# Six-pass graph network over 6250 nodes and 106250 edges

A Trainium2 kernel in raw Bass, and a series of changes to it. Each change is traced through the code, then its result is given.

The kernel alternates edge passes with node phases. An edge pass runs 26 iterations of eight 512-edge slots: GpSimd gathers source rows, the tensor engine transposes and multiplies, the scalar engine empties PSUM and stores rows, and the vector engine works between them. Passes with an entry in `ROOTS` also push two 128-row root tiles per iteration through `root_in`, `ps_root_t`, `root_t`, `ps_root` and `root_all`. A node phase walks ten groups of 640 rows with `over_groups`, each engine working on group `g`, `g - 1` or `g - 2`, mostly in buffers chosen by parity. Every order between engines comes from semaphore waits; the counts of the node phases run on from phase to phase through `NodePhase.start` and `after`.

## The inputs

The reference program's inputs, by name, type and shape:

~~~text
x: float32 [6250, 96]
src: int32 [106250]
dst: int32 [106250]
edge_attr_17: float32 [106250, 17]
edge_attr_32: float32 [106250, 32]
L0_gnn_W1: float32 [96, 17]
L0_gnn_b1: float32 [96]
L0_gnn_W2: float32 [96, 96]
L0_gnn_b2: float32 [96]
L0_gnn_Ws: float32 [96, 96]
L0_gnn_bs: float32 [96]
L0_gnn_Wn: float32 [96, 96]
L0_gnn_bn: float32 [96]
L1_gnn_W1: float32 [96, 96]
L1_gnn_b1: float32 [96]
L1_gnn_W2: float32 [96, 96]
L1_gnn_b2: float32 [96]
L1_gnn_gn1_w: float32 [96]
L1_gnn_gn1_b: float32 [96]
L1_gnn_gn1_a: float32 [96]
L1_gnn_gn2_w: float32 [96]
L1_gnn_gn2_b: float32 [96]
L1_gnn_gn2_a: float32 [96]
L2_gnn_W1_msg: float32 [96, 96]
L2_gnn_W1_edge: float32 [32, 96]
L2_gnn_W1_root: float32 [96, 96]
L2_gnn_b1: float32 [96]
L2_gnn_W2_msg: float32 [96, 96]
L2_gnn_W2_edge: float32 [32, 96]
L2_gnn_W2_root: float32 [96, 96]
L2_gnn_b2: float32 [96]
L3_gnn_W_lin: float32 [96, 96]
L3_gnn_b_lin: float32 [96]
L3_gnn_W_root: float32 [96, 96]
L3_gnn_b_root: float32 [96]
~~~

## The kernel

This version passes the check below. Parts that the changes do not touch are left out, as marked.

~~~python
import concourse.bass as bass
from concourse import mybir
from contextlib import ExitStack
P = 128
D = 96
N = 6250
E = 106250
ED0, ED2 = 17, 32
EPS = 1e-5
TILE = 128
TPC = 4
CHUNK = TILE * TPC
SLOTS = 8
BUFS = 4
ROUNDS = SLOTS // BUFS
CPH = 2
HALVES = SLOTS // CPH
HALF = CHUNK * CPH
STEP = CHUNK * SLOTS
ITERS = -(-E // STEP)
EP = ITERS * STEP
GT = 5
GROUP = GT * P
PAIRS = -(-N // (2 * GROUP))
GROUPS = 2 * PAIRS
NP = GROUPS * GROUP
NT = GROUPS * GT
BLK = 256
NBLK = EP // BLK
SEARCHES = ROUNDS * ITERS
assert SEARCHES >= NT
ROOT_SLOTS = 2
NT_ROOM = ROOT_SLOTS * ITERS
assert NT_ROOM >= NT and SLOTS == 4 * ROOT_SLOTS
COLS = EP // P
PARTS = 3
# ... lines 37 to 40 left out
AHEAD = 2
FILTER, SUM, MAX = "filter", "sum", "max"
PASSES = [FILTER, SUM, SUM, MAX, MAX, SUM]
(M_W2_0, M_WS_0, M_WN_0, M_W1_1, M_W2_1, M_MSG1, M_ROOT1, M_MSG2, M_ROOT2, M_LIN, M_ROOT3) = range(11)
MATS = 11
(C_B1_0, C_B2_0, C_B_1, C_B_2, C_W_1, C_W_2, C_G_1, C_G_2, C_A_1, C_A_2) = range(10)
NCOL = 10
BF16_MAX = 3.3895313892515355e38
def at_least(engine, semaphore, value):
    if isinstance(value, int) and value <= 0:
        return
    engine.wait_ge(semaphore, value)
def settle(engine, tally):
    engine.sem_inc(tally, 1)
def before(i, k, lag):
    return i - (lag > k), (k - lag) % SLOTS
def within(g):
    return not isinstance(g, int) or 0 <= g < GROUPS
def over_groups(engine, step):
    for g in range(2):
        step(g, 0, g)
    with engine.Fori(1, PAIRS - 1) as j:
        for h in range(2):
            step(2 * j + h, j, h)
    for g in range(GROUPS - 2, GROUPS + 2):
        step(g, g // 2, g % 2)
def earlier(j, h, lag):
    return (j - 1 if lag > h else j) if lag < 2 else j - 1, (h - lag) % 2
def build(nc, x, mats, cols, edge_w, part_of, eye, node_ids, src_idx, dst_shifted, blk_first, ea17, ea32, out):
    f32, bf16, i32 = mybir.dt.float32, mybir.dt.bfloat16, mybir.dt.int32
    ALU, ACT, AX = mybir.AluOpType, mybir.ActivationFunctionType, mybir.AxisListType
    with ExitStack() as ctx:
        def sb(name, shape, dt=f32):
            return ctx.enter_context(nc.sbuf_tensor(name, shape, dt))
        def sem(name):
            return ctx.enter_context(nc.semaphore(name))
        def dram(name, shape, dt=f32):
            return nc.dram_tensor(name, shape, dt, kind="Internal").ap()
# ... lines 79 to 103 left out
        eps_sb = sb("eps_sb", [P, 1])
        def mat(m):
            return mats_sb[:, m * D:(m + 1) * D]
        def col(c):
            return cols_sb[:, c:c + 1]
# ... lines 109 to 175 left out
        (G_AMEAN, G_DIFF, G_VAR, G_STD, G_RSTD, G_SCALE, G_PROD, G_SHIFT) = range(8)
        def gcol(c):
            return gn[:, c:c + 1]
        bank = [ctx.enter_context(nc.psum_tensor(f"bank{b}", [P, 512], f32)) for b in range(8)]
# ... lines 180 to 190 left out
        TCUT = [(0, 4), (4, GT)]
# ... lines 192 to 236 left out
        s_rows_out = [sem(f"s_rows_out{k}") for k in range(BUFS)]
        s_tally_sp, s_tally_pool, s_tally_act, s_tally_dve = (sem(f"s_tally_{e}") for e in ("sp", "pool", "act", "dve"))
        GN_STEPS = 9
        pair = {name: [sem(f"n_{name}{h}") for h in range(2)] for name in ("fetched", "new_out", "tab_out")}
        step = {name: sem("n_" + name) for name in (
            "masked", "agg_tr", "agg_ev", "z", "pre", "u", "y", "bn", "mv", "std",
            "rstd", "shift", "new", "new_tr", "new_ev", "tab", "tab_ev", "conv", "conv_ev", "conv_bn", "gn", "relu")}
        counts = {}
        class NodePhase:
            def __init__(self, conv=None, wn=None, finish=False, act=None, norm=False, out=None, table=None,
                         tmat=None, tscale=False, rest=None, keep=None, keep_step=None, scale=None, chain=(None,), made=None):
                self.conv, self.wn, self.finish, self.act, self.norm = conv, wn, finish, act, norm
                self.out, self.table, self.tmat, self.tscale, self.rest, self.scale = out, table, tmat, tscale, rest, scale
                self.has_pre, self.has_u = "pre" in chain, "u" in chain
                self.opening, self.closing = chain[0], chain[-1]
                self.made = made
                self.keep, self.keep_step = keep, keep_step
                self.fetches = not finish
                self.masks = conv is not None or wn is not None
                by_conv, by_mask = GROUPS * (conv is not None), GROUPS * self.masks
                by_norm, by_table, rows_made = GROUPS * norm, GROUPS * (tmat is not None), out is not None
                adds = {
                    "fetched": PAIRS * self.fetches,
                    "new_out": PAIRS * rows_made, "tab_out": PAIRS * (table is not None),
                    "masked": by_mask, "agg_tr": by_mask, "agg_ev": by_mask,
                    "z": GROUPS * (finish or wn is not None), "pre": GROUPS * self.has_pre, "u": GROUPS * self.has_u,
                    "y": by_norm, "bn": by_norm, "mv": by_norm, "std": by_norm, "rstd": by_norm, "shift": by_norm,
                    "new": by_norm, "new_tr": by_table, "new_ev": by_table, "tab": by_table, "tab_ev": by_table,
                    "conv": by_conv, "conv_ev": by_conv, "conv_bn": by_conv, "gn": GN_STEPS * (conv is not None),
                    "relu": GROUPS * finish,
                }
                self.start = {name: counts.get(name, 0) for name in adds}
                for name, n in adds.items():
                    counts[name] = self.start[name] + n
            def after(self, name, n):
                return self.start[name] + n
        n0 = NodePhase(wn=M_WN_0, act="relu", norm=True, rest=rows_a, keep=rows_b, keep_step="new", out=x1,
                       chain=("pre", "y"), made="new")
        n1 = NodePhase(conv=(M_W1_1, C_B_1, C_W_1, C_G_1, C_A_1))
        f1 = NodePhase(finish=True, rest=rows_b, keep=rows_a, keep_step="u", out=h1, chain=("u",), made="u")
        n2 = NodePhase(conv=(M_W2_1, C_B_2, C_W_2, C_G_2, C_A_2))
        f2 = NodePhase(finish=True, norm=True, rest=rows_a, keep=rows_b, keep_step="y", table=t3, tmat=M_MSG1,
                       chain=("y",), made="new")
        n3 = NodePhase(act="leaky", keep=rows_a, keep_step="u", table=t4, tmat=M_MSG2, chain=("pre", "u"), made="u")
        n4 = NodePhase(act="leaky", norm=True, rest=rows_b, keep=rows_b, keep_step="y", table=t5, tmat=M_LIN, tscale=True,
                       chain=("pre", "u", "y"), made="new")
        n5 = NodePhase(act="relu", norm=True, rest=rows_b, keep=rows_a, keep_step="new", out=out, scale=mask_dinv,
                       chain=("pre", "y"), made="new")
        PHASES = [[n0], [n1, f1], [n2, f2], [n3], [n4], [n5]]
        ROOTS = [(rows_a, M_WS_0, False), None, None, (rows_b, M_ROOT1, True), (rows_a, M_ROOT2, False), (rows_b, M_ROOT3, True)]
        def root_start(q):
            return NT_ROOM * sum(r is not None for r in ROOTS[:q])
        def group_rows(table, g):
            return table[bass.ds(g * GROUP, GROUP), :].rearrange("(p t) d -> p t d", p=P)
        block = ctx.enter_context(nc.Block())
        @block.sync
        def _(sp):
            def edge_pass(q, kind):
                flag_row = cap_row if kind == MAX else keep_row
                def load_idx(i, h):
                    sp.dma_start(idx[h][:], src_idx[bass.ds((i - q * ITERS) * HALVES + h, 1), :, :]
                                 .rearrange("a p c -> (a p) c")).then_inc(s_idx[h], 16)
                def load_edges(i, h):
                    if kind == FILTER:
                        at = 0
                        for n in (PARTS, 2, 1):
                            sp.dma_start(edge_in[h][at:at + n * ED0, :],
                                         parts0[bass.ds(i, 1), 0:n, :, h * HALF:(h + 1) * HALF]
                                         .rearrange("a n f e -> (a n f) e")).then_inc(s_edge[h], 16)
                            at += n * ED0
                    if kind == MAX:
                        sp.dma_start(edge_in[h][0:STACK2, :],
                                     parts2[bass.ds(i - q * ITERS, 1), :, :, h * HALF:(h + 1) * HALF]
                                     .rearrange("a n f e -> (a n f) e")).then_inc(s_edge[h], 16)
                def load_raw0(i, b):
                    sp.dma_start(raw0[b][:], ea17[bass.ds(i, 1), :].rearrange("a (p c) -> (a p) c", p=P)).then_inc(s_raw0, 16)
                def store_parts0(i, b):
                    sp.wait_ge(s_split0, i + 1)
                    settle(sp, s_tally_sp)
                    sp.dma_start(parts0[bass.ds(i, 1)].rearrange("a n f e -> (a n f e)").rearrange("(n p c) -> p n c", n=PARTS, p=P),
                                 split0[b][:]).then_inc(s_parts_out0, 16)
                def load_raw2(i):
                    sp.dma_start(raw2[:], ea32[bass.ds(i, 1), :].rearrange("a (p c) -> (a p) c", p=P)).then_inc(s_raw2, 16)
                def store_parts2(i):
                    sp.wait_ge(s_split2, i + 1)
                    settle(sp, s_tally_sp)
                    sp.dma_start(parts2[bass.ds(i, 1)].rearrange("a n f e -> (a n f e)").rearrange("(n p c) -> p n c", n=PARTS, p=P),
                                 split2[:]).then_inc(s_parts_out2, 16)
                def load_flags(i, h):
                    e0 = ((i - q * ITERS) * HALVES + h) * HALF
                    sp.dma_start(flags[h][:], flag_row[:, bass.ds(e0, HALF)].to_broadcast([D, HALF])).then_inc(s_flags[h], 16)
                def load_half(i, h):
                    load_idx_behind(i, h)
                    at_least(sp, s_scan, (i - 1) * SLOTS + (h + 1) * CPH)
                    settle(sp, s_tally_sp)
                    load_edges(i, h)
                    load_flags(i, h)
                def load_idx_behind(i, h):
                    i, h = (i, h + 1) if h + 1 < HALVES else (i + 1, 0)
                    for k in range(h * CPH, (h + 1) * CPH):
                        at_least(sp, s_gath[k], 16 * TPC * i)
                    settle(sp, s_tally_sp)
                    load_idx(i, h)
# ... lines 340 to 387 left out
            def counts_shifted():
                sp.dma_start(cnt_row[:, 0:1], zero_sb[:]).then_inc(s_cnt_out, 16)
                sp.wait_ge(s_cnt, 1)
                sp.dma_start(cnt_row[0, 1:1 + NP].rearrange("(g p t) -> p g t", p=P, t=GT),
                             cnt[:].rearrange("p (g t) -> p g t", t=GT)).then_inc(s_cnt_out, 16)
                sp.wait_ge(s_cnt_out, 32)
                sp.dma_start(cnt_prev[:].rearrange("p (g t) -> p g t", t=GT),
                             cnt_row[0, 0:NP].rearrange("(g p t) -> p g t", p=P, t=GT)).then_inc(s_prev_in, 16)
            def node_phase(ph):
                def one(g, j, h):
                    if ph.out is not None and within(g - 1):
                        _, b = earlier(j, h, 1)
                        sp.wait_ge(step[ph.made], ph.after(ph.made, g))
                        settle(sp, s_tally_sp)
                        sp.dma_start(group_rows(ph.out, g - 1),
                                     ph.keep[:, bass.ds((g - 1) * GT, GT), :].rearrange("p t d -> p (t d)")
                                     ).then_inc(pair["new_out"][b], 16)
                    if ph.table is not None and within(g - 2):
                        sp.wait_ge(step["tab_ev"], ph.after("tab_ev", g - 1))
                        sp.dma_start(group_rows(ph.table, g - 2), tab[h][:]).then_inc(pair["tab_out"][h], 16)
                over_groups(sp, one)
                for h in range(2):
                    if ph.out is not None:
                        sp.wait_ge(pair["new_out"][h], 16 * ph.after("new_out", PAIRS))
                    if ph.table is not None:
                        sp.wait_ge(pair["tab_out"][h], 16 * ph.after("tab_out", PAIRS))
# ... lines 414 to 423 left out
                def gather_chunk(i, k):
                    h = k // CPH
                    pool.wait_ge(s_idx[h], 16 * i + 16)
                    at_least(pool, s_xt, (i - 1) * SLOTS + k + 1)
                    settle(pool, s_tally_pool)
                    for j in range(TPC):
                        c = (k % CPH) * TPC + j
                        pool.indirect_dma_start(rows[k][:, j * D:(j + 1) * D], None, tables[q],
                                                bass.IndirectOffsetOnAxis(ap=idx[h][:, c:c + 1], axis=0)).then_inc(s_gath[k], 16)
                def gather_block(t, m):
                    pool.wait_ge(s_blk_idx, t + 1)
                    at_least(pool, s_in_blk, t - 1)
                    settle(pool, s_tally_pool)
                    pool.indirect_dma_start(blk_row[m][:], None, dst_f.rearrange("(b c) a -> b (c a)", c=BLK),
                                            bass.IndirectOffsetOnAxis(ap=blk_i[m][:], axis=0)).then_inc(s_blk_in[m], 16)
                def iteration(i):
                    for k in range(SLOTS):
                        gather_chunk(i, k)
                        if q == 0 and k % BUFS == BUFS - 1:
                            if isinstance(i, int):
                                pool.wait_ge(s_flag_out, 48)
                            gather_block(i * ROUNDS + k // BUFS, k // BUFS)
# ... lines 446 to 469 left out
        def _(pe):
            def edge_pass(q, kind):
                def hidden(i, k):
                    n, h = i * SLOTS + k, k // CPH
                    lo = (k % CPH) * CHUNK
                    pe.wait_ge(s_edge[h], 16 * PARTS * (i + 1))
                    at_least(pe, s_relu, n)
                    nc.tensor.matmul(ps_hid[0:D, :], w_stack[:], edge_in[h][:, lo:lo + CHUNK],
                                     start=True, stop=True).then_inc(s_hid, 1)
                def filters(i, k):
                    n, b = i * SLOTS + k, k % 2
                    pe.wait_ge(s_relu, n + 1)
                    at_least(pe, s_msg, n - 1)
                    for j in range(TPC):
                        m = nc.tensor.matmul(ps_w[b][:, j * D:(j + 1) * D], hid[b][:, j::TPC], mat(M_W2_0), start=True, stop=True)
                    m.then_inc(s_w, 1)
                def forward(i, k):
# ... lines 487 to 494 left out
                    if kind == MAX:
                        pe.wait_ge(s_edge[h], 16 * (i + 1))
                        for part in range(PARTS):
                            n_rows = (PARTS - part) * ED2
                            nc.tensor.matmul(ps_x[b][0:D, :], w_parts[0:n_rows, part, (q - 2) * D:(q - 1) * D],
                                             edge_in[h][0:n_rows, lo:lo + CHUNK], start=(part == 0), stop=False)
                        for j in range(TPC):
                            m = nc.tensor.matmul(ps_x[b][0:D, j::TPC], source[:, j * D:(j + 1) * D], eye_sb[:],
                                                 start=False, stop=(j == TPC - 1))
                    else:
                        for j in range(TPC):
                            m = nc.tensor.transpose(ps_x[b][0:D, j::TPC], source[:, j * D:(j + 1) * D], eye_sb[:])
                    m.then_inc(s_xt, 1)
                def backward(i, k):
                    n, b = i * SLOTS + k, k % 2
                    pe.wait_ge(s_scan, n + 1)
                    at_least(pe, s_evac, n - 1)
                    for j in range(TPC):
                        m = nc.tensor.transpose(ps_back[b][:, j * D:(j + 1) * D], scan[k % BUFS][:, j::TPC], eye_sb[0:D, 0:D])
                    m.then_inc(s_back, 1)
                def root_step(i, k):
                    m, at = k // 4, k % 4
                    n = root_start(q) + ROOT_SLOTS * (i - q * ITERS) + m
                    if at == 1:
                        pe.wait_ge(s_root_in, n + 1)
                        at_least(pe, s_root_out, n)
                        nc.tensor.transpose(ps_root_t, root_in[:], eye_sb[:]).then_inc(s_root_tr, 1)
                    if at == 3:
                        pe.wait_ge(s_root_ev, n + 1)
                        nc.tensor.matmul(ps_root, root_t[:], mat(ROOTS[q][1]), start=True, stop=True).then_inc(s_root, 1)
                def chunk(i, k, behind):
                    if kind == FILTER:
                        hidden(i, k)
                        if behind >= 1:
                            filters(*before(i, k, 1))
                        if behind >= 2:
                            forward(*before(i, k, 2))
                        if behind >= 3:
                            backward(*before(i, k, 3))
                    else:
                        forward(i, k)
                        if behind >= 1:
                            backward(*before(i, k, 1))
                    if ROOTS[q] is not None:
# ... lines 539 to 552 left out
            def transpose_tiles(dst, src, semaphore):
                for b, (a, e) in enumerate(TCUT):
                    for t in range(a, e):
                        m = nc.tensor.transpose(dst[b][0:D, (t - a) * P:(t - a + 1) * P], src[:, t, :], eye_sb[:])
                m.then_inc(semaphore, 1)
            def conv_phase(ph):
                def one(g, j, h):
                    if within(g):
                        pe.wait_ge(step["masked"], ph.after("masked", g + 1))
                        at_least(pe, step["agg_ev"], ph.after("agg_ev", g))
                        transpose_tiles(ps_t, aggm[h], step["agg_tr"])
                    if within(g - 1):
                        _, b = earlier(j, h, 1)
                        pe.wait_ge(step["agg_ev"], ph.after("agg_ev", g))
                        at_least(pe, step["conv_ev"], ph.after("conv_ev", g - 1))
                        for c in range(2):
                            m = nc.tensor.matmul(ps_c[c][0:D, 0:GROUP // 2], mat(ph.conv[0])[0:D, :],
                                                 agg_t[b][0:D, c * GROUP // 2:(c + 1) * GROUP // 2], start=True, stop=True)
                        m.then_inc(step["conv"], 1)
                over_groups(pe, one)
            def node_phase(ph):
                def one(g, j, h):
                    _, b = earlier(j, h, 1)
                    if ph.tmat is not None and within(g - 2):
                        pe.wait_ge(step[ph.made], ph.after(ph.made, g - 1))
                        at_least(pe, step["new_ev"], ph.after("new_ev", g - 2))
                        transpose_tiles(ps_t2, new[h], step["new_tr"])
                    if ph.wn is not None and within(g):
                        pe.wait_ge(step["masked"], ph.after("masked", g + 1))
                        at_least(pe, step["agg_ev"], ph.after("agg_ev", g))
                        transpose_tiles(ps_t, aggm[h], step["agg_tr"])
                    if (ph.finish or ph.wn is not None) and within(g - 1):
                        at_least(pe, step[ph.opening], ph.after(ph.opening, g - 2))
                        if ph.finish:
                            pe.wait_ge(step["relu"], ph.after("relu", g))
                            for t in range(GT):
                                m = nc.tensor.transpose(ps_z[b][:, t * D:(t + 1) * D], relu_t[b][:, t::GT], eye_sb[0:D, 0:D])
                        else:
                            pe.wait_ge(step["agg_ev"], ph.after("agg_ev", g))
                            for t in range(GT):
                                m = nc.tensor.matmul(ps_z[b][:, t * D:(t + 1) * D], agg_t[b][:, t * P:(t + 1) * P], mat(ph.wn),
                                                     start=True, stop=True)
                        m.then_inc(step["z"], 1)
                    if ph.tmat is not None and within(g - 2):
                        pe.wait_ge(step["new_ev"], ph.after("new_ev", g - 1))
                        at_least(pe, step["tab_ev"], ph.after("tab_ev", g - 2))
                        for t in range(GT):
                            m = nc.tensor.matmul(ps_tab[:, t * D:(t + 1) * D], new_t[:, t * P:(t + 1) * P], mat(ph.tmat),
                                                 start=True, stop=True)
                        m.then_inc(step["tab"], 1)
                if ph.finish or ph.wn is not None or ph.tmat is not None:
                    over_groups(pe, one)
            pe.wait_ge(s_const, 96)
            pe.wait_ge(s_ones, 1)
            pe.wait_ge(s_w_stack, PARTS)
            for q, kind in enumerate(PASSES):
                edge_pass(q, kind)
                for ph in PHASES[q]:
                    if ph.conv is not None:
                        conv_phase(ph)
                    else:
                        node_phase(ph)
        @block.scalar
        def _(act):
            def edge_pass(q, kind):
                def hidden(i, k):
                    n, b = i * SLOTS + k, k % 2
                    act.wait_ge(s_hid, n + 1)
                    at_least(act, s_w, n - 1)
                    nc.scalar.activation(hid[b][0:D, :], ps_hid[0:D, :], ACT.Relu, bias=col(C_B1_0)).then_inc(s_relu, 1)
                def backward(i, k):
                    n, b, m = i * SLOTS + k, k % 2, k % BUFS
                    act.wait_ge(s_back, n + 1)
                    at_least(act, s_rows_out[m], 16 * (i * ROUNDS + k // BUFS))
                    nc.scalar.activation(back[m][:], ps_back[b][:, 0:TPC * D], ACT.Copy).then_inc(s_evac, 1)
                    act.wait_ge(s_evac, n + 1)
                    e0 = (i - q * ITERS) * STEP + k * CHUNK
                    act.dma_start(scan_rows[bass.ds(e0, CHUNK), :].rearrange("(p j) d -> p (j d)", p=P), back[m][:]
                                  ).then_inc(s_rows_out[m], 16)
                def root_step(i, k):
                    m, at = k // 4, k % 4
                    rows_of, _, norm_due = ROOTS[q]
                    tile = ROOT_SLOTS * (i - q * ITERS) + m
                    n = root_start(q) + tile
                    here = rows_of[:, bass.ds(tile, 1), :].rearrange("p a d -> p (a d)")
                    if at == 0:
                        if norm_due:
                            scale, bias = rstd_all[:, bass.ds(tile, 1)], shift_all[:, bass.ds(tile, 1)]
                            nc.scalar.activation(root_in[:], here, ACT.Identity, bias=bias, scale=scale).then_inc(s_root_in, 1)
                            act.wait_ge(s_root_in, n + 1)
                            settle(act, s_tally_act)
                            nc.scalar.activation(here, here, ACT.Identity, bias=bias, scale=scale)
                        else:
                            nc.scalar.activation(root_in[:], here, ACT.Copy).then_inc(s_root_in, 1)
                    if at == 2:
                        act.wait_ge(s_root_tr, n + 1)
                        nc.scalar.activation(root_t[0:D, :], ps_root_t, ACT.Copy).then_inc(s_root_ev, 1)
                    if at == 3:
                        act.wait_ge(s_root, n + 1)
                        settle(act, s_tally_act)
                        nc.scalar.activation(root_all[:, bass.ds(tile, 1), :].rearrange("p a d -> p (a d)"), ps_root, ACT.Copy
                                             ).then_inc(s_root_out, 1)
                lag = 3 if kind == FILTER else 1
                def chunk(i, k, behind):
                    if kind == FILTER:
                        hidden(i, k)
                    if behind >= lag:
                        backward(*before(i, k, lag))
                    if ROOTS[q] is not None:
                        root_step(i, k)
                first, last = q * ITERS, (q + 1) * ITERS - 1
                if q == 0:
                    act.wait_ge(s_res, 16)
                for k in range(SLOTS):
                    chunk(first, k, k)
                with act.Fori(first + 1, last + 1) as i:
                    for k in range(SLOTS):
                        chunk(i, k, SLOTS)
                for k in range(SLOTS - lag, SLOTS):
                    backward(last, k)
            def evacuate(dst, banks, semaphore):
                for b, (a, e) in enumerate(TCUT):
                    m = nc.scalar.activation(dst[0:D, a * P:e * P], banks[b][0:D, 0:(e - a) * P], ACT.Copy)
                m.then_inc(semaphore, 1)
            def conv_phase(ph):
                def one(g, j, h):
                    if within(g):
                        act.wait_ge(step["agg_tr"], ph.after("agg_tr", g + 1))
                        at_least(act, step["conv"], ph.after("conv", g - 1))
                        for b, (a, e) in enumerate(TCUT):
                            m = nc.scalar.activation(agg_t[h][0:D, :].rearrange("d (p t) -> d t p", t=GT)[:, a:e, :],
                                                     ps_t[b][0:D, 0:(e - a) * P].rearrange("d (t p) -> d t p", p=P), ACT.Copy)
                        m.then_inc(step["agg_ev"], 1)
                    if within(g - 1):
                        act.wait_ge(step["conv"], ph.after("conv", g))
                        for c in range(2):
                            m = nc.scalar.activation(conv[:, bass.ds((g - 1) * GROUP + c * (GROUP // 2), GROUP // 2)],
                                                     ps_c[c][0:D, 0:GROUP // 2], ACT.Identity, bias=col(ph.conv[1]))
                        m.then_inc(step["conv_ev"], 1)
                over_groups(act, one)
                act.wait_ge(step["gn"], ph.after("gn", 4))
                nc.scalar.activation(gcol(G_STD), gcol(G_VAR), ACT.Sqrt, bias=eps_sb[0:D, :]).then_inc(step["gn"], 1)
                act.wait_ge(step["gn"], ph.after("gn", GN_STEPS))
            def node_phase(ph):
                def one(g, j, h):
                    if ph.finish and within(g):
                        at_least(act, step["z"], ph.after("z", g - 1))
                        nc.scalar.activation(relu_t[h][:], conv[:, bass.ds(g * GROUP, GROUP)], ACT.Relu,
                                             bias=gcol(G_SHIFT), scale=gcol(G_SCALE)).then_inc(step["relu"], 1)
                    if ph.wn is not None and within(g):
                        act.wait_ge(step["agg_tr"], ph.after("agg_tr", g + 1))
                        at_least(act, step["z"], ph.after("z", g - 1))
                        evacuate(agg_t[h], ps_t, step["agg_ev"])
                    if ph.tmat is not None and within(g - 2):
                        act.wait_ge(step["new_tr"], ph.after("new_tr", g - 1))
                        at_least(act, step["tab"], ph.after("tab", g - 2))
                        evacuate(new_t, ps_t2, step["new_ev"])
                    if ph.norm and within(g - 1):
                        _, b = earlier(j, h, 1)
                        act.wait_ge(step["mv"], ph.after("mv", g))
                        at_least(act, step["rstd"], ph.after("rstd", g - 1))
                        nc.scalar.activation(std[:], mv[b][:, :, 1], ACT.Sqrt, bias=eps_sb[:]).then_inc(step["std"], 1)
                        act.wait_ge(step["shift"], ph.after("shift", g))
                        if ph.tmat is not None:
                            at_least(act, step["new_tr"], ph.after("new_tr", g - 2))
                        settle(act, s_tally_act)
                        for t in range(GT):
                            n = bass.ds((g - 1) * GT + t, 1)
                            target = ph.keep[:, n, :].rearrange("p a d -> p (a d)") if ph.keep_step == "new" else new[b][:, t, :]
                            source = ph.keep[:, n, :].rearrange("p a d -> p (a d)") if ph.keep_step == "y" else y[b][:, t, :]
                            m = nc.scalar.activation(target, source, ACT.Identity, bias=shift_all[:, n], scale=rstd_all[:, n])
                        m.then_inc(step["new"], 1)
                    if ph.tmat is not None and within(g - 2):
                        act.wait_ge(step["tab"], ph.after("tab", g - 1))
                        at_least(act, pair["tab_out"][h], 16 * ph.after("tab_out", j - 1))
                        if ph.tscale:
                            for t in range(GT):
                                m = nc.scalar.activation(tab[h][:, t, :], ps_tab[:, t * D:(t + 1) * D], ACT.Copy,
                                                         scale=dinv[:, bass.ds((g - 2) * GT + t, 1)])
                        else:
                            m = nc.scalar.activation(tab[h][:].rearrange("p t d -> p (t d)"), ps_tab[:, 0:GT * D], ACT.Copy)
                        m.then_inc(step["tab_ev"], 1)
                over_groups(act, one)
            act.wait_ge(s_const, 96)
            act.wait_ge(s_ones, 1)
            for q, kind in enumerate(PASSES):
                edge_pass(q, kind)
                if q == 0:
                    act.wait_ge(s_deg1, 1)
                    nc.scalar.activation(deg_root[:], deg1[:], ACT.Sqrt).then_inc(s_deg_root, 1)
                for ph in PHASES[q]:
                    if ph.conv is not None:
                        conv_phase(ph)
                    else:
                        node_phase(ph)
        @block.vector
        def _(dve):
# ... lines 750 to 769 left out
            def split_weights():
                def part(ins):
                    part.done += 1
                    ins.then_inc(s_w_part, 1)
                    dve.wait_ge(s_w_part, part.done)
# ... lines 775 to 780 left out
                for n in range(1, PARTS):
                    dve.wait_ge(s_w_stack, n)
                    nc.vector.scalar_tensor_tensor(out=w_stack[:], in0=w_parts[:, n, 0:D], scalar=part_of_sb[:, n:n + 1],
                                                   in1=w_stack[:], op0=ALU.mult, op1=ALU.add).then_inc(s_w_stack, 1)
            def split(raw, rest, parts, i, steps, made):
                nc.vector.tensor_copy(parts[:, 0, :], raw[:]).then_inc(steps, 1)
                dve.wait_ge(steps, 3 * i + 1)
                nc.vector.tensor_tensor(rest[:], raw[:], parts[:, 0, :], ALU.subtract).then_inc(steps, 1)
                dve.wait_ge(steps, 3 * i + 2)
                nc.vector.tensor_scalar(parts[:, 1, :], rest[:], 1.0, None, ALU.mult).then_inc(steps, 1)
                dve.wait_ge(steps, 3 * i + 3)
                nc.vector.tensor_tensor(parts[:, 2, :], rest[:], parts[:, 1, :], ALU.subtract).then_inc(made, 1)
                dve.wait_ge(made, i + 1)
            def split_layer0(i, b):
                dve.wait_ge(s_raw0, 16 * max(i + 1, AHEAD) if isinstance(i, int) else 16 * (i + 1))
                if not isinstance(i, int) or i >= AHEAD:
                    dve.wait_ge(s_parts_out0, 16 * i)
                split(raw0[b], rest0, split0[b], i, s_part0, s_split0)
            def split_layer2(i):
                dve.wait_ge(s_raw2, 16 * i + 16)
                at_least(dve, s_parts_out2, 16 * i)
                split(raw2, rest2, split2, i, s_part2, s_split2)
            def count_in_block(i, m):
                t = ROUNDS * i + m
                dve.wait_ge(s_blk_in[m], 16 * (i + 1))
                nc.vector.tensor_scalar(row_le[:], blk_row[m][:], ids_sb[:, bass.ds(t, 1)], None, ALU.is_le, ALU.add,
                                        accum_out=in_blk[:, bass.ds(t, 1)]).then_inc(s_in_blk, 1)
                dve.wait_ge(s_in_blk, t + 1)
            def find_block(t, m):
                nc.vector.tensor_scalar(blk_le[:], first_f[:], ids_sb[:, bass.ds(t, 1)], None, ALU.is_le, ALU.add,
                                        accum_out=blk_cnt[:]).then_inc(s_blk_cnt, 1)
                dve.wait_ge(s_blk_cnt, t + 1)
                nc.vector.tensor_scalar(blk_f[:, bass.ds(t, 1)], blk_cnt[:], -1.0, 0.0, ALU.add, ALU.max)
                nc.vector.tensor_scalar(blk_i[m][:], blk_cnt[:], -1.0, 0.0, ALU.add, ALU.max).then_inc(s_blk_idx, 1)
                dve.wait_ge(s_blk_idx, t + 1)
# ... lines 816 to 834 left out
                def filtered(i, k):
                    n, b = i * SLOTS + k, k % 2
                    dve.wait_ge(s_w, n + 1)
                    dve.wait_ge(s_gath[k], 16 * TPC * (i + 1))
                    at_least(dve, s_xt, n - 1)
                    nc.vector.tensor_tensor(msg[b][:], ps_w[b][:, 0:TPC * D], rows[k][:], ALU.mult).then_inc(s_msg, 1)
# ... lines 841 to 850 left out
                def chunk(i, k, behind):
                    if kind == FILTER:
                        if behind >= 1:
                            filtered(*before(i, k, 1))
                        if behind >= 2:
                            reduce(*before(i, k, 2))
                    else:
                        reduce(i, k)
# ... lines 859 to 885 left out
            def masked(ph, g, j, h):
                dve.wait_ge(pair["fetched"][h], 16 * GT * ph.after("fetched", j + 1))
                at_least(dve, step["agg_tr"], ph.after("agg_tr", g - 1))
                nc.vector.tensor_tensor(aggm[h][:], agg[h][:],
                                        mask[:, bass.ds(g * GT, GT)].unsqueeze(2).to_broadcast([P, GT, D]),
                                        ALU.mult).then_inc(step["masked"], 1)
            def conv_phase(ph):
                def one(g, j, h):
                    if within(g):
                        masked(ph, g, j, h)
                    if within(g - 2):
                        dve.wait_ge(step["conv_ev"], ph.after("conv_ev", g - 1))
                        for c in range(2):
                            n0 = (g - 2) * GROUP + c * (GROUP // 2)
                            width = min(GROUP // 2, N - n0) if isinstance(g, int) else GROUP // 2
                            m = nc.vector.bn_stats(conv_stats[:, bass.ds(2 * (g - 2) + c, 1), :].rearrange("d a s -> d (a s)"),
                                                   conv[:, bass.ds(n0, width)])
                        m.then_inc(step["conv_bn"], 1)
# ... lines 904 to 906 left out
                def gn_after(instruction):
                    instruction.then_inc(step["gn"], 1)
                    dve.wait_ge(step["gn"], ph.after("gn", next(gn_step)))
# ... lines 910 to 920 left out
            def node_phase(ph):
                def chain(g, j, h):
                    now = ps_z[h][:, 0:GT * D].rearrange("p (t d) -> p t d", t=GT)
                    tiles = bass.ds(g * GT, GT)
# ... lines 925 to 941 left out
                    if ph.has_u:
# ... lines 943 to 945 left out
                        if ph.finish:
                            nc.vector.tensor_tensor(target, now, ph.rest[:, tiles, :], ALU.add).then_inc(step["u"], 1)
                        else:
                            m = nc.vector.scalar_tensor_tensor(out=target, in0=now, scalar=0.01, in1=now,
# ... lines 950 to 978 left out
                    for t in range(GT):
                        m = nc.vector.bn_aggr(mv[h][:, t, :], stats[:, t, :])
                    m.then_inc(step["mv"], 1)
                    dve.wait_ge(step["std"], ph.after("std", g + 1))
                    nc.vector.reciprocal(rstd_all[:, tiles], std[:]).then_inc(step["rstd"], 1)
                    dve.wait_ge(step["rstd"], ph.after("rstd", g + 1))
                    nc.vector.scalar_tensor_tensor(out=shift_all[:, tiles], in0=mv[h][:, :, 0], scalar=-1.0,
                                                   in1=rstd_all[:, tiles], op0=ALU.mult, op1=ALU.mult).then_inc(step["shift"], 1)
                def one(g, j, h):
                    if ph.masks and within(g):
                        masked(ph, g, j, h)
                    if within(g - 1):
                        chain(g - 1, *earlier(j, h, 1))
# ... lines 992 to 996 left out
            for q, kind in enumerate(PASSES):
                if q == 2:
                    for h in range(2):
                        dve.wait_ge(pair["new_out"][h], 16 * f1.after("new_out", PAIRS))
                    nc.vector.tensor_tensor(rows_a[:], rows_a[:], rows_b, ALU.add).then_inc(s_sum, 1)
                edge_pass(q, kind)
                if q == 0:
# ... lines 1004 to 1007 left out
                if ROOTS[q] is not None:
                    dve.wait_ge(s_root_out, root_start(q + 1))
                for ph in PHASES[q]:
                    if ph.conv is not None:
# ... lines 1012 to 1014 left out
def kernel(**inputs):
# ... lines 1016 to 1019 left out
    def rows_to(a, n):
        out = np.zeros((n,) + a.shape[1:], a.dtype)
        out[:a.shape[0]] = a
        return out
    def with_bias(w, b=None):
        out = np.zeros((D + 1, D), np.float32)
        out[:D] = w
        if b is not None:
            out[D] = b
        return out
# ... lines 1030 to 1038 left out
    edge_w = np.concatenate([np.tile(v["L0_gnn_W1"].T, (6, 1))] + [
        rows_to(np.tile(v[n], (PARTS, 1)), STACK0) for n in ("L2_gnn_W1_edge", "L2_gnn_W2_edge")], axis=1)
    part_of = np.repeat(np.eye(PARTS, dtype=np.float32), (3 * ED0, 2 * ED0, ED0), axis=0)
    def by_iteration(a, iterations):
        out = np.zeros((iterations, a.shape[1] * STEP), a.dtype)
        out[:ITERS] = rows_to(a, EP).reshape(ITERS, STEP, -1).transpose(0, 2, 1).reshape(ITERS, -1)
        return out
# ... lines 1046 to 1059 left out
    args = [nc.dram_tensor(k, a.shape, mybir.dt.from_np(a.dtype), kind="ExternalInput").ap() for k, a in arrays.items()]
    out = nc.dram_tensor("out", (NP, D), mybir.dt.float32, kind="ExternalOutput").ap()
# ... lines 1062 to 1065 left out
~~~

## The check

Each version is built for the chip and then run in the instruction-level simulator with its race detector on. The run must end, and the outputs must be finite and agree with the reference within bounds. A version can fail by a data race (a PSUM bank conflict among them), a semaphore race, a deadlock, NaN or inf, wrong values, a read of memory that it has not written, or a refusal by the build. The simulator fills memory that was never written with NaN and refuses most reads of bytes that still belong to an earlier tile.

## Change 1, to the kernel above

~~~diff
--- before.py
+++ after.py
@@ -577,21 +577,22 @@
                         pe.wait_ge(step[ph.made], ph.after(ph.made, g - 1))
                         at_least(pe, step["new_ev"], ph.after("new_ev", g - 2))
                         transpose_tiles(ps_t2, new[h], step["new_tr"])
+                    if ph.finish and within(g):
+                        pe.wait_ge(step["relu"], ph.after("relu", g + 1))
+                        at_least(pe, step[ph.opening], ph.after(ph.opening, g - 1))
+                        for t in range(GT):
+                            m = nc.tensor.transpose(ps_z[h][:, t * D:(t + 1) * D], relu_t[h][:, t::GT], eye_sb[0:D, 0:D])
+                        m.then_inc(step["z"], 1)
                     if ph.wn is not None and within(g):
                         pe.wait_ge(step["masked"], ph.after("masked", g + 1))
                         at_least(pe, step["agg_ev"], ph.after("agg_ev", g))
                         transpose_tiles(ps_t, aggm[h], step["agg_tr"])
-                    if (ph.finish or ph.wn is not None) and within(g - 1):
+                    if ph.wn is not None and within(g - 1):
                         at_least(pe, step[ph.opening], ph.after(ph.opening, g - 2))
-                        if ph.finish:
-                            pe.wait_ge(step["relu"], ph.after("relu", g))
-                            for t in range(GT):
-                                m = nc.tensor.transpose(ps_z[b][:, t * D:(t + 1) * D], relu_t[b][:, t::GT], eye_sb[0:D, 0:D])
-                        else:
-                            pe.wait_ge(step["agg_ev"], ph.after("agg_ev", g))
-                            for t in range(GT):
-                                m = nc.tensor.matmul(ps_z[b][:, t * D:(t + 1) * D], agg_t[b][:, t * P:(t + 1) * P], mat(ph.wn),
-                                                     start=True, stop=True)
+                        pe.wait_ge(step["agg_ev"], ph.after("agg_ev", g))
+                        for t in range(GT):
+                            m = nc.tensor.matmul(ps_z[b][:, t * D:(t + 1) * D], agg_t[b][:, t * P:(t + 1) * P], mat(ph.wn),
+                                                 start=True, stop=True)
                         m.then_inc(step["z"], 1)
                     if ph.tmat is not None and within(g - 2):
                         pe.wait_ge(step["new_ev"], ph.after("new_ev", g - 1))
@@ -695,23 +696,24 @@
                 act.wait_ge(step["gn"], ph.after("gn", GN_STEPS))
             def node_phase(ph):
                 def one(g, j, h):
+                    if ph.wn is not None and within(g):
+                        act.wait_ge(step["agg_tr"], ph.after("agg_tr", g + 1))
+                        at_least(act, step["z"], ph.after("z", g - 1))
+                        evacuate(agg_t[h], ps_t, step["agg_ev"])
+                    if ph.norm and within(g - 1):
+                        _, b = earlier(j, h, 1)
+                        act.wait_ge(step["mv"], ph.after("mv", g))
+                        at_least(act, step["rstd"], ph.after("rstd", g - 1))
+                        nc.scalar.activation(std[:], mv[b][:, :, 1], ACT.Sqrt, bias=eps_sb[:]).then_inc(step["std"], 1)
                     if ph.finish and within(g):
                         at_least(act, step["z"], ph.after("z", g - 1))
                         nc.scalar.activation(relu_t[h][:], conv[:, bass.ds(g * GROUP, GROUP)], ACT.Relu,
                                              bias=gcol(G_SHIFT), scale=gcol(G_SCALE)).then_inc(step["relu"], 1)
-                    if ph.wn is not None and within(g):
-                        act.wait_ge(step["agg_tr"], ph.after("agg_tr", g + 1))
-                        at_least(act, step["z"], ph.after("z", g - 1))
-                        evacuate(agg_t[h], ps_t, step["agg_ev"])
                     if ph.tmat is not None and within(g - 2):
                         act.wait_ge(step["new_tr"], ph.after("new_tr", g - 1))
                         at_least(act, step["tab"], ph.after("tab", g - 2))
                         evacuate(new_t, ps_t2, step["new_ev"])
                     if ph.norm and within(g - 1):
-                        _, b = earlier(j, h, 1)
-                        act.wait_ge(step["mv"], ph.after("mv", g))
-                        at_least(act, step["rstd"], ph.after("rstd", g - 1))
-                        nc.scalar.activation(std[:], mv[b][:, :, 1], ACT.Sqrt, bias=eps_sb[:]).then_inc(step["std"], 1)
                         act.wait_ge(step["shift"], ph.after("shift", g))
                         if ph.tmat is not None:
                             at_least(act, step["new_tr"], ph.after("new_tr", g - 2))
~~~

The change issues the finish phases' `ps_z` transposes one group step earlier on the tensor engine, and reorders the scalar engine's `node_phase` so the `std` activation precedes the relu. Two things are to be checked: whether the waits on `mv`, `z`, `relu` and `new_tr` form no cycle across the engines, and whether `ps_z[h]` and `relu_t[h]` are each fully read before their next group overwrites them.

`f2` uses all four semaphores. At step `g` the scalar engine computes `std` for group `g - 1`, which needs `mv` from the vector engine and so `z` of group `g - 1`. The tensor engine now issues that `z` at its step `g - 1`. It needs the relu of group `g - 1` and, ahead of it in the queue, `new` of group `g - 3`; the scalar engine issued both before step `g`. Next comes relu `g`, which waits only for `z` of group `g - 2`. `new_tr` of group `g - 2` needs `new` from scalar step `g - 1`, and `tab` follows relu `g` and `new_ev`, both already issued. No wait points forward. In `n4`, `std` now precedes the evacuation but needs nothing from it.

Group `g` uses `ps_z[h]` and waits for the opening step through group `g - 2`, the last reader of that parity. One `ps_z` takes 480 of a bank's 512 columns, so the two parities cannot share a bank. Relu `g` waits `after("z", g - 1)`, the fifth transpose of group `g - 2`, so `relu_t[h]` has been read.

Verdict: it passes the check.

Result: the version passed the check.

## Change 2, to the kernel above

~~~diff
--- before.py
+++ after.py
@@ -517,7 +517,7 @@
                     n = root_start(q) + ROOT_SLOTS * (i - q * ITERS) + m
                     if at == 1:
                         pe.wait_ge(s_root_in, n + 1)
-                        at_least(pe, s_root_out, n)
+                        at_least(pe, s_root_ev, n)
                         nc.tensor.transpose(ps_root_t, root_in[:], eye_sb[:]).then_inc(s_root_tr, 1)
                     if at == 3:
                         pe.wait_ge(s_root_ev, n + 1)
~~~

The change makes the transpose into `ps_root_t` wait for the previous tile's `s_root_ev` instead of its `s_root_out`. Two things are to be checked: whether the matmul into `ps_root` remains ordered after the scalar engine's read of the previous tile there, and whether the transpose into `ps_root_t` conflicts with no `ps_root` access still in flight, given where the two lie in PSUM.

The matmul into `ps_root` at `at == 3` waits for `s_root_ev` at `n + 1`, the scalar engine's copy into `root_t` at `at == 2` of the same tile. The scalar engine issues that copy after the previous tile's `at == 3` activation, the one that reads `ps_root` into `root_all`. The Trainium skill's PSUM page says ScalarE's queue is strict FIFO and that an attached increment fires on completion, so the count `n + 1` stands only after that read has finished.

The transpose at `at == 1` keeps `pe.wait_ge(s_root_in, n + 1)`. That increment belongs to tile `n`'s `at == 0` activation, again behind tile `n - 1`'s read of `ps_root` in the same FIFO queue. Reaching `n + 1` therefore implies that `s_root_out` has reached `n`, and the replaced wait added no order of its own. The previous matmul into `ps_root` comes earlier on the tensor engine itself, and `act.wait_ge(s_root, ...)` preceded the read. Even with both regions in one bank, no scalar access to `ps_root` is in flight when the transpose starts.

Verdict: it passes the check.

Result: the version passed the check.

## Change 3, on top of change 1

~~~diff
--- before.py
+++ after.py
@@ -696,6 +696,10 @@
                 act.wait_ge(step["gn"], ph.after("gn", GN_STEPS))
             def node_phase(ph):
                 def one(g, j, h):
+                    if ph.finish and within(g):
+                        at_least(act, step["z"], ph.after("z", g - 1))
+                        nc.scalar.activation(relu_t[h][:], conv[:, bass.ds(g * GROUP, GROUP)], ACT.Relu,
+                                             bias=gcol(G_SHIFT), scale=gcol(G_SCALE)).then_inc(step["relu"], 1)
                     if ph.wn is not None and within(g):
                         act.wait_ge(step["agg_tr"], ph.after("agg_tr", g + 1))
                         at_least(act, step["z"], ph.after("z", g - 1))
~~~

The change adds a relu activation block for finish phases at the top of the scalar engine's `node_phase` step, while the identical block after the `std` activation stays. Two things are to be checked: whether the increments of `step["relu"]` match the counts that `NodePhase` records and the tensor engine waits for, and whether no write to `relu_t[h]` can overlap the transposes that read it.

`NodePhase` records `"relu": GROUPS * finish`, ten increments for `f1`, starting at 0. With both blocks present each group increments `step["relu"]` twice, giving 20. The tensor engine waits for `after("relu", g + 1)`, so group 1's wait for 2 opens after group 0's second activation, before `relu_t[1]` is written. The counts do not match.

The first step of `f1` meets a fault sooner. `f1` has neither `wn` nor `norm`, so at `g = 0` the two relu activations stand next to each other, and both write `relu_t[0]`. `n0` has already brought `z` to 10, and both wait for `after("z", -1)`, which is 9. Neither wait covers the first activation's completion. The Trainium skill's ScalarE page says back-to-back ACTIVATEs overlap, so queue position does not separate the writes.

This unordered pair comes before any transpose, since group 0's transposes need the first increment. Both writes carry equal values, so the pair alone breaks only the detector's rule; on a chip, the surplus count is what could let group 1's transposes read stale rows. The second write to `relu_t[0]` races with the first.

Verdict: it fails with a data race.

Result: the version failed with a data race.

~~~text
RaceCondition: Single-core race (core 0)
WRITE(relu_t0) without proper synchronization with prior op WRITE(relu_t0) which is Activation instruction #1319, but this WRITE is only synchronized with Activation instructions through #1318.
Prior Instruction I-7069 : ACT Activation wait:S[n_z]>=9 out=[dt.float32@relu_t0_set:[[640, 96], [1, 640]]] in=[dt.float32@room_c_set:[[6400, 96], [1, 640]], dt.float32@gn_set+7:[[8, 96], [1, 1]], dt.float32@gn_set+5:[[8, 96], [1, 1]], 0] func=ActivationFunctionType.Relu  update:S[n_relu]++1
Current Instruction I-7071 : ACT Activation wait:S[n_z]>=9 out=[dt.float32@relu_t0_set:[[640, 96], [1, 640]]] in=[dt.float32@room_c_set:[[6400, 96], [1, 640]], dt.float32@gn_set+7:[[8, 96], [1, 1]], dt.float32@gn_set+5:[[8, 96], [1, 1]], 0] func=ActivationFunctionType.Relu  update:S[n_relu]++1
~~~
